# Scan phase: scheduling of the adaLN projection's PSUM evacuation on the scalar engine, relative to the interleaved time steps

A Trainium2 kernel in raw Bass, reviewed for correctness before it was run.

## The reference

~~~python
import numpy as np
import jax
import jax.numpy as jnp
def _softmax(x, axis=-1):
    return jax.nn.softmax(x, axis=axis)
def _gelu(x):
    return jax.nn.gelu(x, approximate=True)
def _silu(x):
    return jax.nn.silu(x)
def _sigmoid(x):
    return jax.nn.sigmoid(x)
def _layernorm(x, axis=-1, eps=1e-05):
    m = jnp.mean(x, axis=axis, keepdims=True)
    v = jnp.var(x, axis=axis, keepdims=True)
    return (x - m) / jnp.sqrt(v + eps)
def _scatter_add(tgt, idx, src, axis=0):
    return tgt.at[idx].add(src)
def _segment_sum(src, seg, n):
    return jax.ops.segment_sum(src, seg, n)
kernel_name = 'mk_adaln_attn_ffn_d1_seqx_r4_e9f8de'
def setup_inputs(seed: int=0):
    np.random.seed(seed)
    _w = jnp.asarray
    def _rec_inputs():
        import jax
        import jax.numpy as jnp
        _rk = jax.random.key(seed)
        x = 8.748e-05 + 1 * jax.random.normal(jax.random.fold_in(_rk, 1), (4, 512, 512), jnp.float32)
        _lenS = 512 - jax.random.randint(jax.random.fold_in(_rk, 7), (4,), 0, max(1, 512 // 4) + 1, jnp.int32)
        _lenS2 = 512 - jax.random.randint(jax.random.fold_in(_rk, 8), (4,), 0, max(1, 512 // 4) + 1, jnp.int32)
        cond_2048 = -9.80646e-05 + 1.00041 * jax.random.normal(jax.random.fold_in(_rk, 11), (4, 512), jnp.float32)
        return (x, cond_2048)
    x, cond_2048 = _rec_inputs()
    def _L0_cond_setup():
        import jax, jax.numpy as jnp
        import numpy as np
        DT = 0.01
        EPSILON = 0.08
        ALPHA = 0.7
        BETA = 0.8
        CLAMP = 20.0
        B, T, N = (64, 128, 512)
        def _derivative(q, p, drive, coupling, bias):
            i_couple = jnp.tanh(q) @ coupling.T
            dq = q - q ** 3 / 3.0 - p + drive + i_couple + bias
            dp = EPSILON * (q + ALPHA - BETA * p)
            return (dq, dp)
        def _rk4_step(q, p, drive, coupling, bias):
            dq1, dp1 = _derivative(q, p, drive, coupling, bias)
            dq2, dp2 = _derivative(q + 0.5 * DT * dq1, p + 0.5 * DT * dp1, drive, coupling, bias)
            dq3, dp3 = _derivative(q + 0.5 * DT * dq2, p + 0.5 * DT * dp2, drive, coupling, bias)
            dq4, dp4 = _derivative(q + DT * dq3, p + DT * dp3, drive, coupling, bias)
            q_next = q + DT / 6.0 * (dq1 + 2 * dq2 + 2 * dq3 + dq4)
            p_next = p + DT / 6.0 * (dp1 + 2 * dp2 + 2 * dp3 + dp4)
            q_next = jnp.clip(q_next, -CLAMP, CLAMP)
            p_next = jnp.clip(p_next, -CLAMP, CLAMP)
            return (q_next, p_next)
        key = jax.random.key(seed)
        k1, k2, k3, k4 = jax.random.split(key, 4)
        return {'q0': jax.random.normal(k1, (B, N), dtype=jnp.float32), 'p0': jax.random.normal(k2, (B, N), dtype=jnp.float32), 'input_drive_seq': jax.random.normal(k3, (B, T, N), dtype=jnp.float32), 'coupling': jax.random.normal(k4, (N, N), dtype=jnp.float32) * 0.01, 'bias': jnp.zeros((N,), dtype=jnp.float32)}
    _L0_cond_all = _L0_cond_setup()
    _L0_cond_in = {k: v for k, v in _L0_cond_all.items() if k in ('coupling', 'bias')}
    del _L0_cond_all
    def _L0_attn_setup():
        import jax, jax.numpy as jnp
        import numpy as np
        HIDDEN = 512
        N_HEADS = 16
        HEAD_DIM = HIDDEN // N_HEADS
        ROTARY_DIM = 32
        ROPE_BASE = 10000.0
        NEG_INF = -10000.0
        def _rope_cos_sin(seqlen, dtype):
            inv_freq = 1.0 / ROPE_BASE ** (jnp.arange(0, ROTARY_DIM, 2, dtype=jnp.float32) / ROTARY_DIM)
            t = jnp.arange(seqlen, dtype=jnp.float32)
            freqs = jnp.outer(t, inv_freq)
            return (jnp.cos(freqs).astype(dtype), jnp.sin(freqs).astype(dtype))
        def _apply_rotary(u, cos, sin):
            u_rot, u_pass = (u[..., :ROTARY_DIM], u[..., ROTARY_DIM:])
            u1, u2 = (u_rot[..., :ROTARY_DIM // 2], u_rot[..., ROTARY_DIM // 2:])
            c = cos[None, :, None, :]
            s = sin[None, :, None, :]
            rot = jnp.concatenate([u1 * c - u2 * s, u1 * s + u2 * c], axis=-1)
            return jnp.concatenate([rot, u_pass], axis=-1)
        key = jax.random.key(seed)
        k1, k2, k3 = jax.random.split(key, 3)
        x = jax.random.normal(k1, (2, 512, HIDDEN), dtype=jnp.float32)
        Wqkv_w = jax.random.normal(k2, (3 * HIDDEN, HIDDEN), dtype=jnp.float32) * (1.0 / np.sqrt(HIDDEN))
        Wqkv_b = jax.random.normal(k3, (3 * HIDDEN,), dtype=jnp.float32) * 0.01
        return {'x': x, 'Wqkv_w': Wqkv_w, 'Wqkv_b': Wqkv_b}
    _L0_attn_all = _L0_attn_setup()
    _L0_attn_in = {k: v for k, v in _L0_attn_all.items() if k in ('Wqkv_w', 'Wqkv_b')}
    del _L0_attn_all
    def _L0_cond2_setup():
        import jax, jax.numpy as jnp
        import numpy as np
        DIM = 512
        H = 16
        DH = 128
        INNER = H * DH
        MLP = 4 * DIM
        B, T = (2, 512)
        EPS = 1e-06
        def _ln(x):
            mu = jnp.mean(x, axis=-1, keepdims=True)
            var = jnp.var(x, axis=-1, keepdims=True)
            return (x - mu) * jax.lax.rsqrt(var + EPS)
        key = jax.random.key(seed)
        ks = jax.random.split(key, 12)
        s = 0.02
        return {'x': jax.random.normal(ks[0], (B, T, DIM), jnp.float32), 'timestep_embed': jax.random.normal(ks[1], (B, DIM), jnp.float32), 'ada_w': jax.random.normal(ks[2], (DIM, 6 * DIM), jnp.float32) * s, 'ada_b': jnp.zeros((6 * DIM,), jnp.float32), 'qkv_w': jax.random.normal(ks[3], (DIM, 3 * INNER), jnp.float32) * s, 'qkv_b': jnp.zeros((3 * INNER,), jnp.float32), 'out_w': jax.random.normal(ks[4], (INNER, DIM), jnp.float32) * s, 'out_b': jnp.zeros((DIM,), jnp.float32), 'ffn_w1': jax.random.normal(ks[5], (DIM, MLP), jnp.float32) * s, 'ffn_b1': jnp.zeros((MLP,), jnp.float32), 'ffn_w2': jax.random.normal(ks[6], (MLP, DIM), jnp.float32) * s, 'ffn_b2': jnp.zeros((DIM,), jnp.float32)}
    _L0_cond2_all = _L0_cond2_setup()
    _L0_cond2_in = {k: v for k, v in _L0_cond2_all.items() if k in ('ada_w', 'ada_b', 'qkv_w', 'qkv_b', 'out_w', 'out_b', 'ffn_w1', 'ffn_b1', 'ffn_w2', 'ffn_b2')}
    del _L0_cond2_all
    def _L0_ffn_setup():
        import jax, jax.numpy as jnp
        import numpy as np
        @jax.custom_vjp
        def ste_sign(x):
            return jnp.sign(x)
        def _ste_fwd(x):
            return (jnp.sign(x), None)
        def _ste_bwd(_, g):
            return (g,)
        ste_sign.defvjp(_ste_fwd, _ste_bwd)
        D_MODEL = 512
        D_HIDDEN = 2048
        key = jax.random.key(seed)
        k_x, k_up, k_dn = jax.random.split(key, 3)
        x = jax.random.normal(k_x, (2, 512, D_MODEL), dtype=jnp.float32)
        up_weight = jax.random.normal(k_up, (D_HIDDEN, D_MODEL), dtype=jnp.float32) * 0.02
        down_weight = jax.random.normal(k_dn, (D_MODEL, D_HIDDEN), dtype=jnp.float32) * 0.02
        up_scale = jnp.ones((D_HIDDEN,), dtype=jnp.float32)
        down_scale = jnp.ones((D_MODEL,), dtype=jnp.float32)
        output_scale = jnp.ones((1,), dtype=jnp.float32)
        return {'x': x, 'up_weight': up_weight, 'down_weight': down_weight, 'up_scale': up_scale, 'down_scale': down_scale, 'output_scale': output_scale}
    _L0_ffn_all = _L0_ffn_setup()
    _L0_ffn_in = {k: v for k, v in _L0_ffn_all.items() if k in ('up_weight', 'down_weight', 'up_scale', 'down_scale', 'output_scale')}
    del _L0_ffn_all
    return {'x': x, 'cond_2048': cond_2048, 'L0_cond_coupling': _L0_cond_in['coupling'], 'L0_cond_bias': _L0_cond_in['bias'], 'L0_attn_Wqkv_w': _L0_attn_in['Wqkv_w'], 'L0_attn_Wqkv_b': _L0_attn_in['Wqkv_b'], 'L0_cond2_ada_w': _L0_cond2_in['ada_w'], 'L0_cond2_ada_b': _L0_cond2_in['ada_b'], 'L0_cond2_qkv_w': _L0_cond2_in['qkv_w'], 'L0_cond2_qkv_b': _L0_cond2_in['qkv_b'], 'L0_cond2_out_w': _L0_cond2_in['out_w'], 'L0_cond2_out_b': _L0_cond2_in['out_b'], 'L0_cond2_ffn_w1': _L0_cond2_in['ffn_w1'], 'L0_cond2_ffn_b1': _L0_cond2_in['ffn_b1'], 'L0_cond2_ffn_w2': _L0_cond2_in['ffn_w2'], 'L0_cond2_ffn_b2': _L0_cond2_in['ffn_b2'], 'L0_ffn_up_weight': _L0_ffn_in['up_weight'], 'L0_ffn_down_weight': _L0_ffn_in['down_weight'], 'L0_ffn_up_scale': _L0_ffn_in['up_scale'], 'L0_ffn_down_scale': _L0_ffn_in['down_scale'], 'L0_ffn_output_scale': _L0_ffn_in['output_scale']}
def reference(x, cond_2048, L0_cond_coupling, L0_cond_bias, L0_attn_Wqkv_w, L0_attn_Wqkv_b, L0_cond2_ada_w, L0_cond2_ada_b, L0_cond2_qkv_w, L0_cond2_qkv_b, L0_cond2_out_w, L0_cond2_out_b, L0_cond2_ffn_w1, L0_cond2_ffn_b1, L0_cond2_ffn_w2, L0_cond2_ffn_b2, L0_ffn_up_weight, L0_ffn_down_weight, L0_ffn_up_scale, L0_ffn_down_scale, L0_ffn_output_scale):
    import jax
    import jax.numpy as jnp
    def _L0_cond_ref(q0, p0, input_drive_seq, coupling, bias):
        import jax, jax.numpy as jnp
        import numpy as np
        DT = 0.01
        EPSILON = 0.08
        ALPHA = 0.7
        BETA = 0.8
        CLAMP = 20.0
        B, T, N = (64, 128, 512)
        def _derivative(q, p, drive, coupling, bias):
            i_couple = jnp.tanh(q) @ coupling.T
            dq = q - q ** 3 / 3.0 - p + drive + i_couple + bias
            dp = EPSILON * (q + ALPHA - BETA * p)
            return (dq, dp)
        def _rk4_step(q, p, drive, coupling, bias):
            dq1, dp1 = _derivative(q, p, drive, coupling, bias)
            dq2, dp2 = _derivative(q + 0.5 * DT * dq1, p + 0.5 * DT * dp1, drive, coupling, bias)
            dq3, dp3 = _derivative(q + 0.5 * DT * dq2, p + 0.5 * DT * dp2, drive, coupling, bias)
            dq4, dp4 = _derivative(q + DT * dq3, p + DT * dp3, drive, coupling, bias)
            q_next = q + DT / 6.0 * (dq1 + 2 * dq2 + 2 * dq3 + dq4)
            p_next = p + DT / 6.0 * (dp1 + 2 * dp2 + 2 * dp3 + dp4)
            q_next = jnp.clip(q_next, -CLAMP, CLAMP)
            p_next = jnp.clip(p_next, -CLAMP, CLAMP)
            return (q_next, p_next)
        drive_tbn = jnp.swapaxes(input_drive_seq, 0, 1)
        def scan_fn(carry, drive):
            q, p = carry
            q, p = _rk4_step(q, p, drive, coupling, bias)
            return ((q, p), q)
        (_, _), q_trace_tbn = jax.lax.scan(scan_fn, (q0, p0), drive_tbn)
        return jnp.swapaxes(q_trace_tbn, 0, 1)
    def _L0_attn_ref(x, Wqkv_w, Wqkv_b):
        import jax, jax.numpy as jnp
        import numpy as np
        HIDDEN = 512
        N_HEADS = 16
        HEAD_DIM = HIDDEN // N_HEADS
        ROTARY_DIM = 32
        ROPE_BASE = 10000.0
        NEG_INF = -10000.0
        def _rope_cos_sin(seqlen, dtype):
            inv_freq = 1.0 / ROPE_BASE ** (jnp.arange(0, ROTARY_DIM, 2, dtype=jnp.float32) / ROTARY_DIM)
            t = jnp.arange(seqlen, dtype=jnp.float32)
            freqs = jnp.outer(t, inv_freq)
            return (jnp.cos(freqs).astype(dtype), jnp.sin(freqs).astype(dtype))
        def _apply_rotary(u, cos, sin):
            u_rot, u_pass = (u[..., :ROTARY_DIM], u[..., ROTARY_DIM:])
            u1, u2 = (u_rot[..., :ROTARY_DIM // 2], u_rot[..., ROTARY_DIM // 2:])
            c = cos[None, :, None, :]
            s = sin[None, :, None, :]
            rot = jnp.concatenate([u1 * c - u2 * s, u1 * s + u2 * c], axis=-1)
            return jnp.concatenate([rot, u_pass], axis=-1)
        B, S, _ = x.shape
        qkv = jnp.einsum('bse,oe->bso', x, Wqkv_w) + Wqkv_b
        qkv = qkv.reshape(B, S, 3, N_HEADS, HEAD_DIM)
        cos, sin = _rope_cos_sin(S, x.dtype)
        q = _apply_rotary(qkv[:, :, 0], cos, sin)
        k = _apply_rotary(qkv[:, :, 1], cos, sin)
        v = qkv[:, :, 2]
        scale = 1.0 / np.sqrt(HEAD_DIM)
        scores = jnp.einsum('bthd,bshd->bhts', q, k * scale)
        causal_mask = jnp.triu(jnp.full((S, S), NEG_INF, dtype=scores.dtype), 1)
        scores = scores + causal_mask
        attn = jax.nn.softmax(scores, axis=-1)
        out = jnp.einsum('bhts,bshd->bthd', attn, v)
        return out.reshape(B, S, N_HEADS * HEAD_DIM)
    def _L0_cond2_ref(x, timestep_embed, ada_w, ada_b, qkv_w, qkv_b, out_w, out_b, ffn_w1, ffn_b1, ffn_w2, ffn_b2):
        import jax, jax.numpy as jnp
        import numpy as np
        DIM = 512
        H = 16
        DH = 128
        INNER = H * DH
        MLP = 4 * DIM
        B, T = (2, 512)
        EPS = 1e-06
        def _ln(x):
            mu = jnp.mean(x, axis=-1, keepdims=True)
            var = jnp.var(x, axis=-1, keepdims=True)
            return (x - mu) * jax.lax.rsqrt(var + EPS)
        Bc, Tc, D = x.shape
        ada = (timestep_embed @ ada_w + ada_b)[:, None, :]
        shift1, scale1, gate1, shift2, scale2, gate2 = jnp.split(ada, 6, axis=-1)
        x1 = _ln(x) * (1.0 + scale1) + shift1
        qkv = (x1 @ qkv_w + qkv_b).reshape(Bc, Tc, 3, H, DH)
        q, k, v = (qkv[:, :, 0], qkv[:, :, 1], qkv[:, :, 2])
        scale = DH ** (-0.5)
        attn = jnp.einsum('bthd,bshd->bhts', q, k) * scale
        attn = jax.nn.softmax(attn, axis=-1)
        attn_out = jnp.einsum('bhts,bshd->bthd', attn, v).reshape(Bc, Tc, INNER)
        attn_out = attn_out @ out_w + out_b
        x = x + gate1 * attn_out
        x2 = _ln(x) * (1.0 + scale2) + shift2
        h = jax.nn.gelu(x2 @ ffn_w1 + ffn_b1, approximate=False)
        x = x + gate2 * (h @ ffn_w2 + ffn_b2)
        return x
    def _L0_ffn_ref(x, up_weight, down_weight, up_scale, down_scale, output_scale):
        import jax, jax.numpy as jnp
        import numpy as np
        @jax.custom_vjp
        def ste_sign(x):
            return jnp.sign(x)
        def _ste_fwd(x):
            return (jnp.sign(x), None)
        def _ste_bwd(_, g):
            return (g,)
        ste_sign.defvjp(_ste_fwd, _ste_bwd)
        D_MODEL = 512
        D_HIDDEN = 2048
        up_w = ste_sign(up_weight)
        down_w = ste_sign(down_weight)
        hidden = jnp.einsum('bsd,hd->bsh', x, up_w) * up_scale
        hidden = jax.nn.relu(hidden)
        out = jnp.einsum('bsh,dh->bsd', hidden, down_w) * down_scale
        return out * output_scale
    x = x + _L0_attn_ref(_L0_cond_ref(cond_2048, cond_2048, x, L0_cond_coupling, L0_cond_bias), L0_attn_Wqkv_w, L0_attn_Wqkv_b)
    x = x + _L0_ffn_ref(_L0_cond2_ref(x, cond_2048, L0_cond2_ada_w, L0_cond2_ada_b, L0_cond2_qkv_w, L0_cond2_qkv_b, L0_cond2_out_w, L0_cond2_out_b, L0_cond2_ffn_w1, L0_cond2_ffn_b1, L0_cond2_ffn_w2, L0_cond2_ffn_b2), L0_ffn_up_weight, L0_ffn_down_weight, L0_ffn_up_scale, L0_ffn_down_scale, L0_ffn_output_scale)
    return x
_drawn_inputs = setup_inputs
def setup_inputs(seed=0):
    import zlib
    import numpy as np
    out = dict(_drawn_inputs(seed))
    spreads = {'L0_cond_bias': (0.0, 0.1),
     'L0_cond2_ada_b': (0.0, 0.1),
     'L0_cond2_qkv_b': (0.0, 0.29),
     'L0_cond2_out_b': (0.0, 0.1),
     'L0_cond2_ffn_b1': (0.0, 0.494),
     'L0_cond2_ffn_b2': (0.0, 0.1),
     'L0_ffn_up_scale': (1.0, 0.2),
     'L0_ffn_down_scale': (1.0, 0.2)}
    factors = {'L0_attn_Wqkv_b': 7.643}
    for name, (base, spread) in spreads.items():
        noise = np.random.default_rng([zlib.crc32(name.encode()), seed]).standard_normal(out[name].shape)
        drawn = base * np.exp(spread * noise) if base else spread * noise
        out[name] = jnp.asarray(drawn.astype(out[name].dtype))
    for name, factor in factors.items():
        out[name] = (out[name] * factor).astype(out[name].dtype)
    return out
~~~

## The kernel before

This version passed the check below.

Parts that the change does not touch are left out, as marked.

~~~python
from contextlib import ExitStack
import numpy as np
import concourse.bass as bass
from concourse import mybir
F32 = mybir.dt.float32
F32R = mybir.dt.float32r
F16 = mybir.dt.float16
BF16 = mybir.dt.bfloat16
ALU = mybir.AluOpType
ACT = mybir.ActivationFunctionType
AX = mybir.AxisListType
P = 128
B, T, D = 4, 512, 512
C = D // P
TOK = B * T
TT = T // P
DT, EPSILON, ALPHA, BETA, CLAMP = 0.01, 0.08, 0.7, 0.8, 20.0
STAGES = 4
UNROLL = 4
PE_UNROLL = 2
HALVES = (slice(0, C // 2), slice(C // 2, C))
H = DT / 2
GAIN = [H, H, 2 * H, H / 3]
SCALE = 8192.0
SHIFT_P = ALPHA / BETA
THIRD = 11184810.0 / 2 ** 25
WEIGHTS_OF = [0, 0, 1, 2]
class Count:
    def __init__(self, sem, start=0):
        self.sem, self.now = sem, start
    def inc(self, ins, by=1):
        ins.then_inc(self.sem, by)
        self.now += by
        return self.now
ADA_AT, ADA_PER, ADA_SLOTS = 8, 3, 4
def scan_phase(nc, io, x_dram, trace_dram, ada_dram):
    sems = []
    with ExitStack() as ctx:
        def sb(n, s, d): return ctx.enter_context(nc.sbuf_tensor(n, s, d))
        def ps(n): return ctx.enter_context(nc.psum_tensor(n, [P, 512], F32))
        def sem(n):
            sems.append(nc.alloc_semaphore(n))
            return sems[-1]
        xT = sb("xT", [P, C, B, T], F32)
        drive = sb("drive", [P, C, B, T], F32)
        condT = sb("condT", [P, C, B], F32)
        identity = sb("identity", [P, P], F32)
        rows = sb("rows", [P, 4, D], F32)
        coup = sb("coup", [P, C, D], F32)
        cond_rows = sb("cond_rows", [B, D], F32)
        wT = sb("wT", [P, 3, C, D], F32)
        w_hi = sb("w_hi", [P, 3, C, D], F16)
        w_lo = sb("w_lo", [P, 3, C, D], F16)
        bias_c = sb("bias_c", [P, C], F32)
        bias_s = sb("bias_s", [P, C], F32)
        trace = sb("trace", [P, C, B, T + 1], F32)
        tanh_parts = sb("tanh_parts", [P, 2, C, B, 2], F16)
        tanh_full = sb("tanh_full", [P, 2, C, B], F32)
        scratch = sb("scratch", [P, 8], F32)
        ys = sb("ys", [P, STAGES, C, B, 3], F32)
        q = sb("q", [P, C, B], F32)
        p = sb("p", [P, C, B], F32)
        p_new = sb("p_new", [P, C, B], F32)
        ps_ = sb("p_stages", [P, STAGES, C, B], F32)
        rate = sb("rate", [P, STAGES, C, B], F32)
        net = sb("net", [P, C, B], F32)
        cub = sb("cub", [P, C, B], F32)
        slope = sb("slope", [P, C, B], F32)
        known = sb("known", [P, STAGES, C, B], F32)
        twice = sb("twice", [P, C, B], F32)
        thirds = sb("thirds", [P, STAGES - 1, C, B], F32)
        mix = sb("mix", [P, C, B, 3], F32)
        gq = sb("gq", [P, 2, C, B], F32)
        gp = sb("gp", [P, 4, C, B], F32)
        drive_now = sb("drive_now", [P, C, B], F32)
        factors = sb("factors", [P, 4, C, B], F32)
        p_sum = sb("p_sum", [P, C, B], F32)
        banks = [ps(f"bank{i}") for i in range(4)]
        ada_bank = ps("ada_bank")
        ada = sb("ada", [P, ADA, B], F32)
        ada_bias = sb("ada_bias", [P, ADA], F32)
        ada_w = [xT[:, i, 0:ADA_PER, :].rearrange("p b t -> p (b t)").rearrange("p (k n) -> p k n", k=C) for i in range(ADA_SLOTS)]
        s_rows = [sem(f"s_rows{i}") for i in range(2)]
        s_coup, s_small, s_tr, s_ev, s_w, s_pre = [sem("s_" + n) for n in ("coup", "small", "tr", "ev", "w", "pre")]
        s_bias, s_drive, s_ones = sem("s_bias"), sem("s_drive"), sem("s_ones")
        s_q = sem("s_q")
        s_clip = sem("s_clip")
        s_th = sem("s_th")
        s_tf = sem("s_tf")
        s_tl = sem("s_tl")
        s_mm = sem("s_mm")
        s_rate = sem("s_rate")
        s_net, s_third, s_psum, s_p = sem("s_net"), sem("s_third"), sem("s_psum"), sem("s_p")
        s_dve, s_pool = sem("s_dve"), sem("s_pool")
        s_now, s_factors = sem("s_now"), sem("s_factors")
        s_trace = sem("s_trace")
        s_table, s_out = sem("s_table"), sem("s_out")
        s_x_out, s_ada_bias, s_ada, s_ada_done = sem("s_x_out"), sem("s_ada_bias"), sem("s_ada"), sem("s_ada_done")
        s_ada_w = [sem(f"s_ada_w{i}") for i in range(ADA_SLOTS)]
        block = ctx.enter_context(nc.Block())
        x_tiles = io["x"].rearrange("b (i r p) d -> (b i) p r d", p=P, r=2)
        PAIRS = B * TT // 2
        @block.sync
        def _(sp):
            sp.dma_start(coup[:, :, :], io["L0_cond_coupling"].rearrange("(c p) k -> p c k", p=P)).then_inc(s_coup, 16)
            for j in range(PAIRS):
                if j >= 2:
                    sp.wait_ge(s_tr, C + 2 * (j - 1))
                sp.dma_start(rows[:, 2 * (j % 2):2 * (j % 2) + 2, :], x_tiles[j]).then_inc(s_rows[j % 2], 16)
            sp.wait_ge(s_ev, 3 * C + 2 * PAIRS)
            sp.dma_start(x_dram, xT[:, :, :, :]).then_inc(s_x_out, 16)
            with nc.allow_non_contiguous_dma(reason="3072 bias values, once"):
                sp.dma_start(ada_bias[:, :], io["L0_cond2_ada_b"].rearrange("(m p) -> p m", p=P)).then_inc(s_ada_bias, 16)
            ada_w_view = io["L0_cond2_ada_w"].rearrange("(c p) n -> p c n", p=P)
            sp.wait_ge(s_x_out, 16)
            sp.wait_ge(s_drive, 2 * PAIRS)
            for e in range(ADA // ADA_PER):
                if e >= ADA_SLOTS:
                    sp.wait_ge(s_ada, (e - ADA_SLOTS + 1) * ADA_PER)
                sp.dma_start(ada_w[e % ADA_SLOTS], ada_w_view[:, :, e * ADA_PER * P:(e + 1) * ADA_PER * P]).then_inc(s_ada_w[e % ADA_SLOTS], 16)
            sp.wait_ge(s_ada_done, ADA)
            sp.dma_start(ada_dram, ada[:, :, :]).then_inc(s_out, 16)
            sp.wait_ge(s_trace, 1)
            sp.dma_start(trace_dram, trace[:, :, :, 1:T + 1]).then_inc(s_out, 16)
            sp.wait_ge(s_out, 32)
        @block.scalar
        def _(act):
            act.dma_start(identity[:, :], io["const_identity"]).then_inc(s_small, 16)
            act.dma_start(cond_rows[:, :], io["cond_2048"]).then_inc(s_small, 16)
            with nc.allow_non_contiguous_dma(reason="512 bias values, once"):
                act.dma_start(bias_c[:, :], io["L0_cond_bias"].rearrange("(c p) -> p c", p=P)).then_inc(s_small, 16)
            act.wait_ge(s_pre, 1)
            act.activation(scratch[:, 4:8], scratch[:, 0:4], ACT.Tanh).then_inc(s_table, 1)
            act.wait_ge(s_bias, 1)
            for j in range(2 * PAIRS):
                b, i = j // TT, j % TT
                act.wait_ge(s_ev, 3 * C + j + 1)
                for c in range(C):
                    last = act.activation(drive[:, c, b, i * P:(i + 1) * P], xT[:, c, b, i * P:(i + 1) * P], ACT.Identity,
                                          bias=bias_s[:, c:c + 1], scale=SCALE)
                last.then_inc(s_drive, 1)
            def one_step(t):
                for s in range(STAGES):
                    u = s % 2
                    for half, at in enumerate(HALVES):
                        act.wait_ge(s_q, t * 2 * STAGES + (2 * s + half + 1))
                        act.activation(tanh_parts[:, u, at, :, 0], ys[:, s, at, :, 2], ACT.Tanh, scale=1.0 / SCALE).then_inc(s_th, 1)
                        act.activation(tanh_full[:, u, at], ys[:, s, at, :, 2], ACT.Tanh, scale=1.0 / SCALE).then_inc(s_tf, 1)
            def ada_block(m):
                act.activation(ada[:, m, :], ada_bank[:, m * B:(m + 1) * B], ACT.Identity, bias=ada_bias[:, m:m + 1]).then_inc(s_ada_done, 1)
            for t in range(T):
                one_step(t)
                if ADA_AT <= t < ADA_AT + ADA:
                    if t == ADA_AT:
                        act.wait_ge(s_ada_bias, 16)
                    act.wait_ge(s_ada, t - ADA_AT + 1)
                    ada_block(t - ADA_AT)
        @block.tensor
        def _(pe):
            pe.wait_ge(s_small, 48)
            pe.wait_ge(s_coup, 16)
            for k in range(C):
                for m in range(C):
                    last = pe.matmul(banks[k][:, m * P:(m + 1) * P], coup[:, m, k * P:(k + 1) * P], identity[:, :],
                                     is_transpose=True, start=(m == 0), stop=(m == C - 1), skip_group_check=True)
                last.then_inc(s_tr, 1)
            for j in range(2 * PAIRS):
                if j % 2 == 0:
                    pe.wait_ge(s_rows[(j // 2) % 2], 16 * (j // 4 + 1))
                pe.wait_ge(s_ev, 3 * (j + 1) if j < C else 2 * C + j + 1)
                for c in range(C):
                    last = pe.matmul(banks[j % 4][:, c * P:(c + 1) * P], rows[:, j % 4, c * P:(c + 1) * P], identity[:, :],
                                     is_transpose=True, start=(c == 0), stop=(c == C - 1), skip_group_check=True)
                last.then_inc(s_tr, 1)
            pe.wait_ge(s_ev, 2 * C + 2 * PAIRS + 1)
            for c in range(C):
                last = pe.matmul(banks[0][:, c * B:(c + 1) * B], cond_rows[:, c * P:(c + 1) * P], identity[0:B, 0:B],
                                 start=(c == 0), stop=(c == C - 1), skip_group_check=True)
            last.then_inc(s_tr, 1)
            pe.wait_ge(s_w, 3)
            pe.wait_ge(s_ones, 1)
            def ada_part(m, k):
                e = m // ADA_PER
                if m % ADA_PER == 0 and k == 0:
                    pe.wait_ge(s_ada_w[e % ADA_SLOTS], 16 * (e // ADA_SLOTS + 1))
                at = m % ADA_PER * P
                return pe.matmul(ada_bank[:, m * B:(m + 1) * B], ada_w[e % ADA_SLOTS][:, k, at:at + P], condT[:, k, :],
                                 start=(m == 0 and k == 0), stop=(m == ADA - 1 and k == C - 1), skip_group_check=True)
            def one_step(t, ada_m=None):
                for s in range(STAGES):
                    u, w_of = s % 2, WEIGHTS_OF[s]
                    out = banks[2 * u:2 * u + 2]
                    def low_blocks(outputs, inputs):
                        for m in outputs:
                            sums = out[m // 2][:, (m % 2) * 3 * B:(m % 2 + 1) * 3 * B].rearrange("p (b n) -> p b n", n=3)
                            for k in inputs:
                                pe.matmul(sums[:, :, 2], w_lo[:, w_of, k, m * P:(m + 1) * P], tanh_parts[:, u, k, :, 0],
                                          start=(m % 2 == 0 and k == 0), stop=False, skip_group_check=True)
                    def high_blocks(outputs, inputs):
                        for m in outputs:
                            sums = out[m // 2][:, (m % 2) * 3 * B:(m % 2 + 1) * 3 * B].rearrange("p (b n) -> p b n", n=3)
                            for k in inputs:
                                last = pe.matmul(sums[:, :, 1:3], w_hi[:, w_of, k, m * P:(m + 1) * P], tanh_parts[:, u, k],
                                                 start=False, stop=(m % 2 == 1 and k == C - 1), skip_group_check=True)
                        return last
                    pe.wait_ge(s_th, t * 2 * STAGES + (2 * s + 1))
                    low_blocks((0, 1, 2, 3), (0, 1))
                    pe.wait_ge(s_th, t * 2 * STAGES + (2 * s + 2))
                    low_blocks((0, 1, 2, 3), (2, 3))
                    pe.wait_ge(s_tl, t * 2 * STAGES + (2 * s + 1))
                    high_blocks((0, 1), (0, 1))
                    pe.wait_ge(s_tl, t * 2 * STAGES + (2 * s + 2))
                    high_blocks((0, 1), (2, 3)).then_inc(s_mm, 1)
                    high_blocks((2, 3), (0, 1, 2, 3)).then_inc(s_mm, 1)
                    if ada_m is not None:
                        part = ada_part(ada_m, s)
                        if s == STAGES - 1:
                            part.then_inc(s_ada, 1)
            with pe.Fori(0, ADA_AT // PE_UNROLL) as steps:
                for i in range(PE_UNROLL):
                    one_step(steps * PE_UNROLL + i)
            for m in range(ADA):
                one_step(ADA_AT + m, m)
            with pe.Fori(0, (T - ADA_AT - ADA) // PE_UNROLL) as steps:
                for i in range(PE_UNROLL):
                    one_step(steps * PE_UNROLL + (i + ADA_AT + ADA))
        @block.vector
        def _(v):
            v.memset(scratch[:, 0:4], 0.0).then_inc(s_pre, 1)
            v.wait_ge(s_small, 48)
            v.tensor_scalar(bias_s[:, :], bias_c[:, :], SHIFT_P, SCALE, ALU.subtract, ALU.mult).then_inc(s_bias, 1)
            for k in range(C):
                v.wait_ge(s_tr, k + 1)
                for i, gain in enumerate((H, 2 * H, H / 3)):
                    v.tensor_scalar(wT[:, i, k, :], banks[k][:, :], gain * SCALE, None, ALU.mult).then_inc(s_ev, 1)
            v.wait_ge(s_ev, 3 * C)
            v.tensor_copy(w_hi[:, :, :, :], wT[:, :, :, :]).then_inc(s_w, 1)
            v.wait_ge(s_w, 1)
            v.tensor_tensor(w_lo[:, :, :, :], wT[:, :, :, :], w_hi[:, :, :, :], ALU.subtract).then_inc(s_w, 1)
            for j in range(2 * PAIRS):
                b, i = j // TT, j % TT
                v.wait_ge(s_tr, C + j + 1)
                v.tensor_copy(xT[:, :, b, i * P:(i + 1) * P], banks[j % 4][:, :].rearrange("p (c t) -> p c t", c=C)).then_inc(s_ev, 1)
            v.wait_ge(s_tr, C + 2 * PAIRS + 1)
            condv = banks[0][:, 0:C * B].rearrange("p (c b) -> p c b", c=C)
            v.tensor_copy(condT[:, :, :], condv).then_inc(s_w, 1)
            v.wait_ge(s_w, 3)
            v.memset(mix[:, :, :, 0], 0.0)
            v.memset(mix[:, :, :, 2], 1.0)
            v.tensor_scalar(p[:, :, :], condT[:, :, :], SHIFT_P, SCALE, ALU.subtract, ALU.mult).then_inc(s_p, 1)
            for i in range(4):
                last = v.memset(banks[i][:, 0:C // 2 * B * 3], 1.0)
            last.then_inc(s_ones, 1)
            v.tensor_scalar(ys[:, 0, :, :, 2], condT[:, :, :], SCALE, None, ALU.mult).then_inc(s_q, 2)
            v.wait_ge(s_q, 2)
            v.wait_ge(s_ones, 1)
            n = 0
            marks = {}
            def own(name, ins):
                nonlocal n
                ins.then_inc(s_dve, 1)
                n += 1
                marks[name] = n
            def after(name):
                if name in marks:
                    v.wait_ge(s_dve, marks[name])
            def stt(out, in0, scalar, in1, op0=ALU.mult, op1=ALU.add):
                return v.scalar_tensor_tensor(out=out, in0=in0, scalar=scalar, in1=in1, op0=op0, op1=op1)
            def low_part(t, s, half):
                u, at = s % 2, HALVES[half]
                v.wait_ge(s_tf, t * 2 * STAGES + (2 * s + half + 1))
                v.tensor_tensor(tanh_parts[:, u, at, :, 1], tanh_full[:, u, at], tanh_parts[:, u, at, :, 0],
                                ALU.subtract).then_inc(s_tl, 1)
            def result(t, s, between=None):
                u, to = s % 2, (s + 1) % STAGES
                for half, at in enumerate(HALVES):
                    v.wait_ge(s_mm, t * 2 * STAGES + (2 * s + half + 1))
                    if half == 0 and s != 2:
                        after("base")
                    v.tensor_tensor_scan(ys[:, to, at].rearrange("p c b n -> p (c b n)"), mix[:, at].rearrange("p c b n -> p (c b n)"),
                                         banks[2 * u + half][:, 0:C // 2 * B * 3], 0.0, ALU.mult, ALU.add).then_inc(s_q, 1)
                    if half == 0 and between is not None:
                        between()
            def cubed(y, gain=1.0):
                own("cub", stt(cub[:, :, :], y, -gain / (3.0 * SCALE * SCALE), y, ALU.mult, ALU.mult))
            def sloped(y, first=1.0):
                after("cub")
                own("slope", stt(slope[:, :, :], cub[:, :, :], first, y, ALU.add, ALU.mult))
            def based(s, of):
                own("base", stt(mix[:, :, :, 1], slope[:, :, :], GAIN[s], of))
            y1, y2, y3 = [ys[:, s, :, :, 2] for s in (1, 2, 3)]
            def stage_0(t):
                v.wait_ge(s_q, t * 2 * STAGES + 2)
                v.tensor_scalar(q[:, :, :], ys[:, 0, :, :, 2], -CLAMP * SCALE, CLAMP * SCALE, ALU.max, ALU.min).then_inc(s_clip, 1)
                low_part(t, 0, 0)
                v.wait_ge(s_clip, t + 1)
                cubed(q[:, :, :], GAIN[0])
                low_part(t, 0, 1)
                sloped(q[:, :, :], 1.0 + GAIN[0])
                v.wait_ge(s_net, t + 1)
                stt(rate[:, 0], p[:, :, :], -BETA, q[:, :, :]).then_inc(s_rate, 1)
                after("slope")
                own("base", stt(mix[:, :, :, 1], net[:, :, :], H, slope[:, :, :]))
                def between():
                    v.wait_ge(s_rate, t * 3 + 1)
                    own("p_1", stt(ps_[:, 1], rate[:, 0], EPSILON * H, p[:, :, :]))
                result(t, 0, between)
            def stage_1(t):
                own("known_0", stt(known[:, 0], net[:, :, :], H, q[:, :, :]))
                v.wait_ge(s_q, t * 2 * STAGES + 4)
                cubed(y1)
                after("known_0")
                own("known", stt(known[:, 1], rate[:, 0], -EPSILON * H * H, known[:, 0]))
                low_part(t, 1, 0)
                sloped(y1)
                low_part(t, 1, 1)
                after("slope")
                based(1, known[:, 1])
                stt(rate[:, 1], ps_[:, 1], -BETA, y1).then_inc(s_rate, 1)
                v.wait_ge(s_third, t + 1)
                own("third_1", stt(thirds[:, 1], y1, THIRD, thirds[:, 0]))
                v.wait_ge(s_rate, t * 3 + 2)
                own("p_2", stt(ps_[:, 2], rate[:, 1], EPSILON * H, p[:, :, :]))
                def between():
                    own("twice", stt(twice[:, :, :], net[:, :, :], 2 * H, q[:, :, :]))
                result(t, 1, between)
            def stage_2(t):
                after("twice")
                own("known", stt(known[:, 2], rate[:, 1], -2 * EPSILON * H * H, twice[:, :, :]))
                v.wait_ge(s_q, t * 2 * STAGES + 6)
                cubed(y2)
                stt(rate[:, 2], ps_[:, 2], -BETA, y2).then_inc(s_rate, 1)
                low_part(t, 2, 0)
                sloped(y2)
                low_part(t, 2, 1)
                own("third_2", stt(thirds[:, 2], y2, 2 * THIRD, thirds[:, 1]))
                after("slope")
                based(2, known[:, 2])
                v.wait_ge(s_rate, t * 3 + 3)
                own("p_3", stt(ps_[:, 3], rate[:, 2], 2 * EPSILON * H, p[:, :, :]))
                after("base")
                own("late", stt(known[:, 3], rate[:, 2], -2 * EPSILON * H * H / 3, thirds[:, 2]))
                result(t, 2)
            def stage_3(t):
                v.wait_ge(s_q, t * 2 * STAGES + 8)
                own("rate_3", stt(rate[:, 3], ps_[:, 3], -BETA, y3))
                cubed(y3, GAIN[3])
                low_part(t, 3, 0)
                sloped(y3, THIRD + GAIN[3])
                low_part(t, 3, 1)
                v.wait_ge(s_psum, t + 1)
                own("moved", stt(p_new[:, :, :], rate[:, 3], EPSILON * H / 3, p_sum[:, :, :]))
                after("slope")
                own("base", v.tensor_tensor(mix[:, :, :, 1], slope[:, :, :], known[:, 3], ALU.add))
                after("moved")
                v.tensor_scalar(p[:, :, :], p_new[:, :, :], (-CLAMP - SHIFT_P) * SCALE, (CLAMP - SHIFT_P) * SCALE,
                                ALU.max, ALU.min).then_inc(s_p, 1)
# ... lines 358 to 415 left out
PARTS = (0, 1)
PRODUCTS = ((0, 0), (0, 1), (1, 0))
# ... lines 418 to 426 left out
NEG_INF = -10000.0
PT_SCALE = 8192.0
V_SCALE = 64.0
ROUND_TILES = ((0, 1), (2,), (3,))
ROUND_BLOCKS = [[(i, j) for i in tiles for j in range(i + 1)] for tiles in ROUND_TILES]
ROUNDS = B * M0 * 3
# ... lines 433 to 439 left out
AHEAD = 9
TILES = [Tile(n) for n in range(12 * B)]
def tile_of(n):
    return TILES[n] if 0 <= n < len(TILES) else None
def causal_phase(nc, io, x_dram, trace_dram, xa_dram):
    sems = []
    with ExitStack() as ctx:
        def sb(n, s, d=F32): return ctx.enter_context(nc.sbuf_tensor(n, s, d))
        def sem(n):
            sems.append(nc.alloc_semaphore(n))
            return sems[-1]
        def ps(n): return ctx.enter_context(nc.psum_tensor(n, [P, 512], F32))
# ... lines 452 to 492 left out
        MT = 3 * D // P
        KEY_SCALE = float(1.0 / np.sqrt(DH0))
        UNSCALE = 1.0 / SCALE
# ... lines 496 to 856 left out
ADA = 6 * D // P
# ... lines 858 to 861 left out
GROUP = 4
GROUPS = H1 // GROUP
INNER = H1 * DH1
HEADS = B * H1
TILES_V = TT
LN_EPS = 1e-6
# ... lines 868 to 914 left out
def attention_phase(nc, io, xa_dram, ada_dram, n1_dram, n2_dram, base_dram):
    sems = []
    plan = Plan()
    with ExitStack() as ctx:
        def sb(n, s, d=F32): return ctx.enter_context(nc.sbuf_tensor("t_" + n, s, d))
        def ps(n): return ctx.enter_context(nc.psum_tensor("t_" + n, [P, 512], F32))
        def sem(n):
            sems.append(nc.alloc_semaphore("t_" + n))
# ... lines 923 to 927 left out
        bias_rows, bias = sb("bias_rows", [56, P]), sb("bias", [P, 56])
        ada = sb("ada", [P, ADA, B])
        one_plus, gated = sb("one_plus", [P, 2, C, B]), sb("gated", [P, 2, C, B])
        x_p = [sb(f"x{p}", [P, C, T], F32R) for p in PARTS]
# ... lines 932 to 946 left out
        dev, var, inv, rstd = [sb(n, [P, T]) for n in ("dev", "var", "inv", "rstd")]
        s_ident, s_rows, s_ada, s_mean_f, s_mean_w = [sem(n) for n in ("ident", "rows", "ada", "mean_f", "mean_w")]
        s_bturn, s_bias, s_own = sem("bturn"), sem("bias"), sem("own")
        s_rqk, s_qkhi, s_qklo, s_rvo, s_vohi, s_volo = [sem(n) for n in ("rqk", "qkhi", "qklo", "rvo", "vohi", "volo")]
# ... lines 951 to 958 left out
        SCORE_SCALE = float(DH1) ** -0.5
        qkv_w = io["L0_cond2_qkv_w"].rearrange("(c p) n -> p c n", p=P)
        out_w = io["L0_cond2_out_w"].rearrange("(h p) n -> p h n", p=P)
        LAST = len(plan.norms) - 1
        SHIFTS, SCALES, GATES = {1: SHIFT1, 2: SHIFT2}, {1: SCALE1, 2: SCALE2}, {1: GATE1, 2: GATE2}
# ... lines 964 to 1196 left out
        def _(act):
            act.dma_start(bias_rows[0:48, :], io["L0_cond2_qkv_b"].rearrange("(m p) -> m p", p=P)).then_inc(s_rows, 16)
            act.dma_start(bias_rows[48:52, :], io["L0_cond2_out_b"].rearrange("(m p) -> m p", p=P)).then_inc(s_rows, 16)
            act.dma_start(bias_rows[52:56, :], io["L0_cond2_ffn_b2"].rearrange("(m p) -> m p", p=P)).then_inc(s_rows, 16)
            act.dma_start(ada[:, :, :], ada_dram).then_inc(s_ada, 16)
            def weights_high(h):
                for x in range(2):
# ... lines 1204 to 1276 left out
            START_AT = {2: 0, 10: 1, 35: 2, 51: 3}
# ... lines 1278 to 1284 left out
            norm_deviation(0)
            act.wait_ge(s_ada, 16)
            act.wait_ge(s_own, 2)
            for c in range(C):
# ... lines 1289 to 1350 left out
        def _(v):
# ... lines 1352 to 1442 left out
            v.tensor_copy(bias[:, :], score_bank[0][:, 0:56]).then_inc(s_bias, 1)
            v.wait_ge(s_ada, 16)
            v.wait_ge(s_bias, 1)
            for kind in (1, 2):
# ... lines 1447 to 1522 left out
HIDDEN = 4 * D
HT = HIDDEN // P
def ffn_phase(nc, io, sign, parts_dram, ada_dram, base_dram, result):
    with ExitStack() as ctx:
        tag = "b_" if sign else "g_"
        def sb(n, s, d=F32): return ctx.enter_context(nc.sbuf_tensor(tag + n, s, d))
        def sem(n): return ctx.enter_context(nc.semaphore(tag + n))
        WP = (0,) if sign else PARTS
        RAW = 4 if sign else 3
# ... lines 1532 to 1541 left out
        acc = [ctx.enter_context(nc.psum_tensor(f"{tag}acc{i}", [P, 512], F32)) for i in range(C)]
        hb = [ctx.enter_context(nc.psum_tensor(f"{tag}hb{i}", [P, 512], F32)) for i in range(2)]
# ... lines 1544 to 1551 left out
        if sign:
# ... lines 1553 to 1559 left out
            tb = [ctx.enter_context(nc.psum_tensor(f"{tag}tb{i}", [P, 512], F32)) for i in range(2)]
        block = ctx.enter_context(nc.Block())
        LOADS = 8
# ... lines 1563 to 1572 left out
        FIRST_LOADS = 2
        TURNS = 4 * LOADS
        def turns_at(j):
            return range(4 * FIRST_LOADS + 3 * j, min(TURNS, 4 * FIRST_LOADS + 3 * (j + 1)))
        X_AT, TOKENS_AT = 8, 3
# ... lines 1578 to 1809 left out
_INS = ['x', 'cond_2048', 'L0_cond_coupling', 'L0_cond_bias', 'L0_attn_Wqkv_w', 'L0_attn_Wqkv_b', 'L0_cond2_ada_w',
# ... lines 1811 to 1825 left out
def program(nc, io, out):
    def dram(name, dt=F32): return nc.dram_tensor(name, (P, C, B, T), dt, kind="Internal").ap()
# ... lines 1828 to 1830 left out
    ada_dram = nc.dram_tensor("ada_t", (P, ADA, B), F32, kind="Internal").ap()
# ... lines 1832 to 1836 left out
def kernel(**inputs):
# ... lines 1838 to 1843 left out
    for name, a in host.items():
        arrays[name + "_dram"] = a
        io[name] = nc.dram_tensor(name + "_dram", a.shape, mybir.dt.from_np(a.dtype), kind="ExternalInput").ap()
    out = nc.dram_tensor("out_dram", (B, T, D), F32, kind="ExternalOutput").ap()
# ... lines 1848 to 1850 left out
~~~

## The change

The adaLN projection (24 output blocks of 128) is interleaved with the recurrent scan: the tensor engine adds one K-slice per RK4 stage during steps 8 to 31. The scalar engine then adds the bias and moves each block from `ada_bank` to `ada`. This version evacuates block m one time step later, after the activations of step `ADA_AT + m + 1`. By then the `s_ada` wait should already be met, so the scalar engine need not stall behind the last projection matmul at the end of a step.

~~~diff
--- before.py
+++ after.py
@@ -149,13 +149,13 @@
             def ada_block(m):
                 act.activation(ada[:, m, :], ada_bank[:, m * B:(m + 1) * B], ACT.Identity, bias=ada_bias[:, m:m + 1]).then_inc(s_ada_done, 1)
             for t in range(T):
                 one_step(t)
-                if ADA_AT <= t < ADA_AT + ADA:
-                    if t == ADA_AT:
+                if ADA_AT < t <= ADA_AT + ADA:
+                    if t == ADA_AT + 1:
                         act.wait_ge(s_ada_bias, 16)
-                    act.wait_ge(s_ada, t - ADA_AT + 1)
-                    ada_block(t - ADA_AT)
+                    act.wait_ge(s_ada, t - ADA_AT)
+                    ada_block(t - ADA_AT - 1)
         @block.tensor
         def _(pe):
             pe.wait_ge(s_small, 48)
             pe.wait_ge(s_coup, 16)
~~~

## The check

The check is the build for the chip, then a run in the instruction-level simulator with its race detector on. The run must end, and the outputs must be finite and agree with the reference within bounds. The ways it can end:

A. it passes
B. a data race: two accesses to the same memory (SBUF, PSUM or DRAM) that nothing orders, a PSUM bank conflict among them
C. a semaphore race: a wait that different increments can meet, or an increment or clear that is not ordered with a wait and can change what the wait sees
D. deadlock or hang: instructions wait on each other for ever, whether the build finds the cycle, the simulator stops, or the run times out
E. NaN or inf turns up in an output or on the way
F. wrong values: finite, but they differ from the reference by more than the check allows
G. a read of memory that was never written or still holds another tile's data, or an access out of bounds
H. the build refuses the kernel: no space, an operand or instruction that the hardware rules do not allow, or a check of the builder such as low-precision accumulation
I. the chip stops the program with an error

## The review, before the run

**Counts and indices.** The guard `ADA_AT < t <= ADA_AT + ADA` admits t = 9..32, which is 24 trips. `ada_block(t - ADA_AT - 1)` covers m = 0..23, each once. The wait `act.wait_ge(s_ada, t - ADA_AT)` asks for m + 1, which the tensor engine reaches after `ada_part(m, 3)` in step 8 + m. The last trip, t = 32, needs 24, and 24 increments exist. `s_ada_done` still ends at 24, so `sp.wait_ge(s_ada_done, ADA)` is met. T is 512, so no trip is cut off.

**Deadlock.** The scalar engine now waits for a value produced one step earlier. The sync engine's waits on `s_ada` (3, 6, 9, 12) are unchanged. No cycle appears.

**Semaphore order.** `s_ada` is incremented by the tensor engine alone and is not cleared inside the block. It may stand at m + 2 when the scalar engine asks for m + 1. That is harmless for a `wait_ge`, and the sync engine already waits on it in the same way.

**SBUF.** `ada[:, m, :]` has one writer and is read by DMA after all 24 increments. `ada_bias` is still awaited before its first use, at t = 9. The `ada_w` slots that alias `xT` are refilled under `s_ada`, which still counts matmul completion. The evacuation does not touch them.

**PSUM values.** Block m occupies columns 4m..4m+3 of `ada_bank`. Only m = 0, k = 0 sets `start`, so later blocks overwrite on clear bits and then accumulate. The later read finds the finished block, so the values are right if accesses do not collide.

**PSUM bank `ada_bank`, tensor writes against scalar reads.** This is the place that deserves the least trust. All 24 blocks share one bank.

In the old order, the scalar engine read block m at the end of step 8 + m, after `s_ada >= m + 1`. The next write to that bank, `ada_part(m + 1, 0)`, lies behind `pe.wait_ge(s_th, t * 2 * STAGES + (2 * s + 1))` of the following step. The scalar engine raises that value only after the evacuation in its own program. Bank accesses therefore strictly alternated.

In the new order, take m = 0. The scalar engine reads columns 0..3 after its step 9 activations, having waited only for `s_ada >= 1`. In step 9 the tensor engine runs `one_step(ADA_AT + m, m)` with m = 1 and writes columns 4..7 of the same bank after each stage.

- `ada_part(1, 3)` waits on `s_th` and on `s_tl` up to 9·8 + 8 = 80. The last of these comes from the vector engine's low part, which needs `s_tf` = 80. The scalar engine raises that just before `ada_block(0)`, so the write does not follow the read.
- The read does not follow the write either, because that would need `s_ada >= 2`.
- `ada_part(1, 2)` is issued after stage 2's second `s_mm` increment. The chain `s_mm`, `s_q`, scalar engine therefore does not cover it.

The pair is unordered for m = 0..22. At m = 23 the tensor engine has left the projection.

The columns are disjoint, but that does not help. The Trainium skill's "PSUM — Partial Sum Buffer" page says a matmul write and a scalar read of one bank and quadrant collide even at disjoint columns, and that guarding must be by bank. All 128 partitions are used, so every quadrant is shared.

In time the read probably ends first. About a dozen matmuls and a vector subtraction stand between `s_tf` = 80 and `ada_part(1, 3)`. That is luck of timing and no semaphore enforces it. A detector that works on ordering will report it, while one that needs actual overlap might not.

The scan's own banks are safe: `banks[2 * u + half]` alternates by stage and half, and each reuse lies behind `s_q` and `s_th`.

**Numerics.** Unchanged.

Chances: A 0.22, B 0.71, C 0.02, D 0.01, E 0.01, F 0.01, G 0.01, H 0.005, I 0.005.

Forecast: B.

## The result

The version failed with a data race.

~~~text
PsumBankConflict: PSUM bank conflict (core 0): Activation READ(ada_bank) and the earlier PE WRITE(ada_bank) both use PSUM bank 4, partitions 0-31, and nothing orders them: the earlier instruction is PE instruction #1339 and engine Activation is only synchronized with PE instructions through #1338. Two engines may not access one 2048-byte PSUM bank within the same 32-partition quadrant at the same time, reads included and whether or not their bytes overlap (here partitions 0-127 on PE and 0-127 on Activation): the bank is one single-ported RAM per partition and the hardware does not arbitrate. On trn2 the NEFF runs to completion and NRT reports TRAINIUM_NC_ERROR_TYPE_PSUM_COLLISION (NRT_EXEC_COMPLETED_WITH_ERR, code 1004), a colliding read can return corrupted data and a colliding Activation or DVE write is mostly dropped; measured for every pairing of a PE write, an Activation read or write and a DVE read or write in one block, clean across quadrants and across banks. Order the two with a semaphore wait, or put them on different banks. (neuron-cc's scheduler fences such pairs, in a pass concourse does not run; Tile serializes the accesses to each PSUM bank.)
Prior Instruction I-13227 :  PE Matmult out=[dt.float32@ada_bank_set+4:[[512, 128], [1, 4]]] in=[dt.float32@condT_set+8:[[16, 128], [1, 4]], dt.float32@xT_set+896:[[8192, 128], [1, 128]]] start_tensor_calc=False stop_tensor_calc=False tile_size=(128, 128) tile_position=(0, 0) 
Current Instruction I-419 : ACT Activation wait:S[s_ada]>=1 out=[dt.float32@ada_set:[[96, 128], [1, 4]]] in=[dt.float32@ada_bank_set:[[512, 128], [1, 4]], dt.float32@ada_bias_set:[[24, 128], [1, 1]], 1, 0] func=ActivationFunctionType.Identity  update:S[s_ada_done]++1
~~~

## The repair

A later version passed the same check. Against the failing version:

~~~diff
--- before.py
+++ after.py
@@ -144,23 +144,23 @@
                     u = s % 2
                     for half, at in enumerate(HALVES):
                         act.wait_ge(s_q, t * 2 * STAGES + (2 * s + half + 1))
                         act.activation(tanh_parts[:, u, at, :, 0], ys[:, s, at, :, 2], ACT.Tanh, scale=1.0 / SCALE).then_inc(s_th, 1)
                         act.activation(tanh_full[:, u, at], ys[:, s, at, :, 2], ACT.Tanh, scale=1.0 / SCALE).then_inc(s_tf, 1)
             def ada_block(m):
                 act.activation(ada[:, m, :], ada_bank[:, m * B:(m + 1) * B], ACT.Identity, bias=ada_bias[:, m:m + 1]).then_inc(s_ada_done, 1)
             for t in range(T):
                 one_step(t)
-                if ADA_AT < t <= ADA_AT + ADA:
-                    if t == ADA_AT + 1:
+                if ADA_AT + ADA <= t < ADA_AT + 2 * ADA:
+                    if t == ADA_AT + ADA:
                         act.wait_ge(s_ada_bias, 16)
-                    act.wait_ge(s_ada, t - ADA_AT)
-                    ada_block(t - ADA_AT - 1)
+                        act.wait_ge(s_ada, ADA)
+                    ada_block(t - ADA_AT - ADA)
         @block.tensor
         def _(pe):
             pe.wait_ge(s_small, 48)
             pe.wait_ge(s_coup, 16)
             for k in range(C):
                 for m in range(C):
                     last = pe.matmul(banks[k][:, m * P:(m + 1) * P], coup[:, m, k * P:(k + 1) * P], identity[:, :],
                                      is_transpose=True, start=(m == 0), stop=(m == C - 1), skip_group_check=True)
                 last.then_inc(s_tr, 1)
~~~

## Why

**The fault.** Two changed lines cause it: `act.wait_ge(s_ada, t - ADA_AT)` and `ada_block(t - ADA_AT - 1)`. All 24 blocks live in the one bank `ada_bank`. The scalar engine now reads block m in the step in which the tensor engine writes block m + 1. Its wait covers only block m.

**Which accesses the tool names.** The activation has `wait:S[s_ada]>=1`, reads `ada_bank_set` at offset 0 and writes `ada_set` at offset 0. That is `ada_block(0)`, run at t = 9.

The matmul writes `ada_bank_set+4`, so m = 1 (m·B = 4). It reads `condT_set+8`, so k = 2. It also reads `xT_set+896` = 2·384 + 128, which again gives k = 2 and m = 1. It is `ada_part(1, 2)`, issued in stage 2 of step 9.

**Why nothing orders them.**
- By step 9 stage 3, the scalar engine has waited for `s_q` = 9·8 + 8 = 80.
- The vector engine's `result(9, 2)` raises that value after waiting for `s_mm` = 78, which sits on the last matmul of `high_blocks((2, 3), (0, 1, 2, 3)).then_inc(s_mm, 1)`.
- `ada_part(ada_m, s)` comes one instruction later and carries no increment when s = 2.
- The next increment on `s_ada` is on `ada_part(1, 3)` and makes it 2. The scalar engine asks only for 1.

The matmul count agrees with the tool's numbers:
- Setup issues 16 + 64 + 4 = 84 matmuls.
- Steps 0 to 7 issue 8·128 = 1024.
- Step 8 issues 132.
- Stages 0 and 1 of step 9 issue 66.
- Stage 2 issues 32 before its projection part.

The sum is 1338, the last instruction the tool calls synchronized. `ada_part(1, 2)` is #1339.

`ada_part(1, 3)` is unordered with the same read by the code. It waits for `s_tl` = 80, which depends on activations before `ada_block(0)` but not on `ada_block(0)` itself. The one message printed names the other pair, so the tool did not show this one. By the code, the same holds for every m from 0 to 22. At m = 23 (t = 32) the tensor engine has left the projection.

**Before the change.** The read of block m waited for `s_ada` ≥ m + 1 within step 8 + m. The next write to the bank lay behind an `s_th` increment that the scalar engine makes after that read. Accesses alternated, and that version passed.

**The repair.** The new guard `ADA_AT + ADA <= t < ADA_AT + 2 * ADA` moves the reads to t = 32..55. By the code this move is what removes the fault: from stage 1 of step 32 on, the scalar engine's `s_q` waits depend on matmuls issued after `ada_part(23, 3)`. The single `act.wait_ge(s_ada, ADA)` before the first read states the same order directly: it waits for 24, which `ada_part(23, 3)` raises as the last write to the bank in this phase. No projection write follows, so one wait covers all 24 reads.

`ada_block(t - ADA_AT - ADA)` only re-indexes, so m still runs 0 to 23 and `s_ada_done` still ends at 24. The `s_ada_bias` wait only moves along with the first trip and has no part in the fault.

This is a cure by semaphore order, not a silencing of the check. The repaired version passed.

**Not settled.** The message speaks of missing order, so it does not show whether the two accesses overlapped in simulated time or whether any value came out wrong. No run shows whether either placement saves time.

## On a chip

It could do harm: the Trainium skill's "PSUM — Partial Sum Buffer" page says a matmul write and a scalar-engine read of one bank and quadrant at the same time raise `PSUM_COLLISION`, even at disjoint columns, and the read can return wrong data. The missing order rests on the code and the tool message. Whether the accesses would actually coincide in time on a chip is not shown.

## The review in hindsight

The forecast and the cause were right. The deciding step was to ask what the scalar engine has waited for when it reads block 0, and to compare that with the writes of block 1: "The read does not follow the write either, because that would need `s_ada >= 2`." The review then noticed that `ada_part(1, 2)` falls after the second `s_mm` increment of its stage. The tool reported exactly this pair, with #1338 and #1339 on either side of the boundary.

One flaw is of emphasis. The review treated `ada_part(1, 3)` as the main pair and weighed timing only for it ("In time the read probably ends first"). For `ada_part(1, 2)` the doubt runs the other way: the matmul is issued earlier and probably ends before the read, yet no increment proves it. The review had already found that the `s_mm`, `s_q` chain does not cover this write; counting 84 + 1024 + 132 + 66 + 32 would have added its number, #1339. The 0.22 left on passing came partly from doubt about whether the detector goes by order or by overlap, and the message speaks of order.

## What to carry to other kernels

When a read of PSUM is moved later to avoid a stall, list every access by another engine to the same bank and quadrant that can now come between, and not only the writes to the columns being read. The wait must cover every such access that can be issued before the read, and something must hold the next one back until the read is done. An instruction placed just after the one that carries a semaphore increment is not covered by that increment. If the blocks share one bank, one option is to read them all after the last write, behind a wait for the final count; check then that no other engine touches the bank until the reads are done.
